# A change to a kernel

A Trainium2 kernel in raw Bass. Each change is traced through the code before it is run; then its result is given, and at the end why.

## The inputs

From the reference program:

~~~python
kernel_name = 'mk_recurrent_d1_jaxref_r8_b316b1'
~~~

The reference program's inputs, by name, type and shape:

~~~text
L0_attn_u: float32 [4, 256, 256]
L0_attn_W_in: float32 [1156, 256]
L0_attn_W_conv: float32 [640, 1, 4]
L0_attn_b_conv: float32 [640]
L0_attn_dt_bias: float32 [4]
L0_attn_A_log: float32 [4]
L0_attn_D: float32 [4]
L0_attn_norm_w: float32 [512]
L0_attn_W_out: float32 [256, 512]
L0_ffn_wg: float32 [256, 8]
L0_ffn_fc1_w: float32 [8, 256, 1024]
L0_ffn_fc1_b: float32 [8, 1024]
L0_ffn_fc2_w: float32 [8, 1024, 256]
L0_ffn_fc2_b: float32 [8, 256]
~~~

## The kernel

This version passes the check below. Parts that the changes do not touch are left out, as marked.

~~~python
from contextlib import ExitStack
import concourse.bass as bass
from concourse import mybir
F32 = mybir.dt.float32
BF16 = mybir.dt.bfloat16
I32 = mybir.dt.int32
U32 = mybir.dt.uint32
F16 = mybir.dt.float16
ALU = mybir.AluOpType
ACT = mybir.ActivationFunctionType
AX_X = mybir.AxisListType.X
P = 128
TAPS = 4
EPS = 1e-5
XN_SCALE = 1024.0
GATE_SCALE = 4096.0
TINY = 2.0 ** -43
EXP1 = float(1 << 23)
DROPPED = float(1 << 20)
def layer(nc, x, w_in_t, w_small, head_params, channel_params, w_out_t,
          fc1_w, fc1_b, fc2_w, fc2_b, out):
    TOKENS, DM = x.shape
    KD = DM // P
    TILES = TOKENS // P
    HEADS = head_params.shape[1] // 3
    DI = w_out_t.shape[0]
    HT = DI // P
    STATE = (w_in_t.shape[1] - 2 * DI - HEADS) // 2
    EXPERTS, _, HIDDEN = fc1_w.shape
    FT = HIDDEN // P
    CHOICES = 2
    Q = CHOICES * TILES
    CAP = CHOICES * TOKENS // EXPERTS
    CH = CAP // P
    PARTS = 2
    SPAN = 512
    SPANS = TOKENS // SPAN
    SEQ = 256
    SEQS = TOKENS // SEQ
    NSMALL = HEADS + EXPERTS
    CTILES = HT + 1
    NX = CTILES * SPANS
    EARLY = CTILES
    NCONV = 7
    assert HT == HEADS and STATE == 64 and CH == 2 and KD == 2
    xn_dram = nc.dram_tensor("xn_rows", [TOKENS, PARTS * DM], F16).ap()
    moe_dram = nc.dram_tensor("moe_rows", [TOKENS, DM], F32).ap()
    decay_dram = nc.dram_tensor("decay_rows", [TILES * HEADS, P], F32).ap()
    with ExitStack() as ctx:
        def sb(name, shape, dt=F32):
            return ctx.enter_context(nc.sbuf_tensor(name, shape, dt))
        def sem(name):
            return ctx.enter_context(nc.semaphore(name))
        bank = [ctx.enter_context(nc.psum_tensor(f"bank{i}", [P, 512], F32)) for i in range(8)]
# ... lines 55 to 57 left out
        win = sb("win", [P, KD, w_in_t.shape[1]])
# ... lines 59 to 62 left out
        wout = sb("wout", [P, HT, DM])
# ... lines 64 to 71 left out
        ones = sb("ones", [P, P])
# ... lines 73 to 108 left out
        gsum = sb("gsum", [P, SEQ])
        rms = sb("rms", [P, 3, TILES])
# ... lines 111 to 124 left out
        to_half = sb("to_half", [P, EXPERTS])
        fc1_back = sb("fc1_back", [P, EXPERTS])
        eo = sb("eo", [P, 2, CH, DM])
        nothing = sb("nothing", [P, 2])
        zeros = eo[:, :, :, :].rearrange("p u h c -> p (u h c)")
        xn = hid[:, 0, :, :].rearrange("p f s -> p (f s)").rearrange("p (t c) -> p t c", c=DM)
        onehot = hid[:, 1, :, :].rearrange("p f s -> p (f s)").bitcast(F16).rearrange("p (q s) -> p q s", q=Q)
        x_tok = xn_t[:, :, :].rearrange("p k t -> p (k t)")[:, 0:2 * HT * P].rearrange(
            "p (c h l) -> p c h l", c=2, h=HT)
        s_out = win[:, :, :].rearrange("p k c -> p (k c)")[:, 0:TILES * (DM + 1)].rearrange(
            "p (t c) -> p t c", t=TILES)
        was_xh = xh[:, :, :, :].rearrange("p t a c -> p (t a c)").bitcast(F32)
        g = was_xh[:, 0:HT * SEQ].rearrange("p (h l) -> p h l", h=HT)
        gsq = was_xh[:, HT * SEQ:2 * HT * SEQ].rearrange("p (h l) -> p h l", h=HT)
        g_last = w1s[:, 0, 0, :, :].rearrange("p k f -> p (k f)").bitcast(F32).rearrange("p (h l) -> p h l", h=HT)
        gs = [g] * (SEQS - 1) + [g_last]
        def rows_of(a):
            return a.rearrange("p k f -> p (k f)").rearrange("p (t c) -> p t c", c=DM)
        moe, x_again, moe_s = rows_of(w1[:, 0, :, :]), rows_of(w1[:, 1, :, :]), w2[:, 0, :, :]
        x_loaded = [sem(f"x_loaded{i}") for i in range(2)]
# ... lines 145 to 159 left out
        dve_steps = sem("dve_steps")
# ... lines 161 to 216 left out
        mix_ready = sem("mix_ready")
        xt_psum = sem("xt_psum")
        xt_ready = sem("xt_ready")
        y_psum = sem("y_psum")
        y_read = sem("y_read")
        g_ready = sem("g_ready")
        gsq_ready = sem("gsq_ready")
        gsum_half = sem("gsum_half")
        b1_read = sem("b1_read")
        gsum_ready = sem("gsum_ready")
        s_psum = sem("s_psum")
        s_ready = sem("s_ready")
        x_reloaded = sem("x_reloaded")
        moe_loaded = [sem(f"moe_loaded{i}") for i in range(4)]
        moe_silu = sem("moe_silu")
        product_ready = sem("product_ready")
        out_ready = sem("out_ready")
        stored = sem("stored")
        x_v = x.rearrange("(t p) d -> p t d", p=P)
        xn_v = xn_dram.rearrange("(t p) d -> p t d", p=P)
        out_v = out.rearrange("(t p) d -> p t d", p=P)
        moe_v = moe_dram.rearrange("(t p) d -> p t d", p=P)
        win_v = w_in_t.rearrange("(k p) c -> p k c", p=P)
        w1_v = fc1_w.rearrange("e (k p) f -> e p k f", p=P)
        w2_v = fc2_w.rearrange("e (f p) d -> e p f d", p=P)
        decay_v = decay_dram.rearrange("(b r) l -> b (r l)", b=SEQS)
        HALF = TILES // 2
        E = EXPERTS
        dt_bias = heads[:, 0:HEADS]
        a_log = heads[:, HEADS:2 * HEADS]
        def d_skip(h):
            return heads[:, 2 * HEADS + h:2 * HEADS + h + 1]
        def tap(c, j):
            return taps[:, c * TAPS + j:c * TAPS + j + 1]
        def conv_bias(c):
            return chan[:, CTILES * TAPS + c:CTILES * TAPS + c + 1]
        def norm_w(h):
            return chan[:, CTILES * TAPS + CTILES + h:CTILES * TAPS + CTILES + h + 1]
        Z = [(m, n) for n in range(SPANS) for m in range(HT)]
        X = [(m, n) for n in range(SPANS) for m in [HT] + list(range(HT))]
        Z_BANK = [5, 6, 7, 4, 0, 1, 4, 0]
        X_BANK = [5, 6, 7]
        PROJ = ([("z", j) for j in range(6)] + [("x", 0), ("x", 1), ("x", 2), ("z", 6), ("z", 7)]
                + [("x", j) for j in range(3, NX)])
        WARM_UP = 14
        TRANSPOSED, FC1_BANKS, CB_BANK, Y_BANKS = 0, [1, 2, 3, 4], 5, [6, 7]
        S_BANKS = [Y_BANKS, Y_BANKS, [3, 4], Y_BANKS]
        NB1 = len(FC1_BANKS)
        FIRST_SUMS = bank[3][:, TILES * NSMALL:TILES * NSMALL + 2]
        B1_TOTALS = bank[3][:, TILES * NSMALL + 2:TILES * NSMALL + 2 + EXPERTS]
        TURNED = bank[3][0:TILES * HEADS, P:2 * P]
        TABLE = bank[2][:, P:P + CH * 4 * EXPERTS].rearrange("p (h j e) -> p h j e", h=CH, j=4)
        PRODUCTS = [(0, 0), (0, 1), (1, 0)]
        def proj_index(kind, j):
            return PROJ.index((kind, j)) + 1
        block = ctx.enter_context(nc.Block())
        @block.sync
        def _(sp):
            def load_w1(e):
                sp.dma_start(w1[:, e % 2, :, :], w1_v[e:e + 1].rearrange("e p k f -> (e p) k f")
                             ).then_inc(w1_loaded[e % 2], 16)
            def load_w2(e):
                sp.dma_start(w2[:, e % 3, :, :], w2_v[e:e + 1].rearrange("e p f d -> (e p) f d")
                             ).then_inc(w2_loaded[e % 3], 16)
                sp.dma_start(b2[:, e % 3, :], fc2_b[e:e + 1].to_broadcast([P, DM])).then_inc(b2_loaded[e % 3], 16)
            def load_decays(b):
                sp.dma_start(decays[:, :, :].rearrange("p h l -> p (h l)"),
                             decay_v[b:b + 1].to_broadcast([P, 2 * HEADS * P])).then_inc(decays_loaded, 16)
            for i in range(2):
                half = slice(i * HALF, (i + 1) * HALF)
                sp.dma_start(x_sb[:, half, :], x_v[:, half, :]).then_inc(x_loaded[i], 16)
            for n in range(2):
                c = slice(n * DI, DI if n == 0 else w_in_t.shape[1])
                sp.dma_start(win[:, :, c], win_v[:, :, c]).then_inc(win_loaded[n], 16)
            load_w1(0)
            load_w1(1)
            sp.wait_ge(zeros_ready, 1)
            for i in range(TOKENS // (4 * P)):
                dst = moe_dram[i * 4 * P:(i + 1) * 4 * P, :].rearrange("(p r) c -> p (r c)", p=P)
                sp.dma_start(dst, zeros).then_inc(moe_cleared, 16)
            load_w2(0)
            for i in range(2):
                half = slice(i * HALF, (i + 1) * HALF)
                sp.wait_ge(xn_split, (i + 1) * HALF)
                sp.dma_start(xn_v[:, half, :], xh[:, half, :, :].rearrange("p t a c -> p t (a c)")
                             ).then_inc(xn_stored, 16)
            load_w2(1)
            sp.dma_start(wout[:, :, :], w_out_t.rearrange("(h p) d -> p h d", p=P)).then_inc(wout_loaded, 16)
            load_w2(2)
            sp.wait_ge(w1_split, 1)
            load_w1(2)
            sp.wait_ge(decay_t_ready, 1)
            sp.dma_start(decay_dram, decay_t[:, :]).then_inc(decay_stored, 16)
            sp.wait_ge(decay_stored, 16)
            load_decays(0)
            sp.wait_ge(w1_split, 2)
            load_w1(3)
            for e in range(E):
                if e + 4 < E:
                    sp.wait_ge(w1_split, e + 3)
                    load_w1(e + 4)
                if e % 2 == 0 and e // 2 + 1 < SEQS:
                    sp.wait_ge(mix_scanned, 2 * HEADS * (e // 2 + 1))
                    load_decays(e // 2 + 1)
                if e == E - 3:
                    sp.wait_ge(w1_split, E)
                    sp.dma_start(x_again, x_v).then_inc(x_reloaded, 16)
                if e + 3 < E:
                    sp.wait_ge(fc2_psum, CH * (e + 1))
                    sp.wait_ge(eo_biased, CH * (e + 1))
                    load_w2(e + 3)
            for u in range(2):
                for h in range(CH):
                    sp.wait_ge(rows_scattered[u][h], 16 * E // 2)
            for i in range(4):
                t = slice(2 * i, 2 * i + 2)
                sp.dma_start(moe[:, t, :], moe_v[:, t, :]).then_inc(moe_loaded[i], 16)
            for i in range(4):
                t = slice(2 * i, 2 * i + 2)
                sp.wait_ge(out_ready, i + 1)
                sp.dma_start(out_v[:, t, :], moe[:, t, :]).then_inc(stored, 16)
            sp.wait_ge(stored, 64)
        @block.gpsimd
        def _(pool):
            G = nc.gpsimd
            G.memset(zeros, 0.0).then_inc(zeros_ready, 1)
            G.memset(ident_row[:, :], 0.0).then_inc(blanks_ready, 1)
            G.memset(ident16[:, :], 0.0).then_inc(blanks_ready, 1)
            G.memset(before16[:, :], 1.0).then_inc(blanks_ready, 1)
            pool.wait_ge(blanks_ready, 3)
            G.affine_select(out=ident[:, :], in_=ident[:, :], compare_op=ALU.not_equal, fill=1.0,
                            base=0, pattern=[[-1, P]], channel_multiplier=1).then_inc(masks_ready, 1)
            G.iota(prefer[:, :], pattern=[[-1, EXPERTS]], base=EXPERTS, channel_multiplier=0,
                   allow_small_or_imprecise_dtypes=True).then_inc(masks_ready, 1)
            G.affine_select(out=ident16[:, :], in_=ident16[:, :], compare_op=ALU.not_equal, fill=1.0,
                            base=0, pattern=[[-1, P]], channel_multiplier=1).then_inc(masks_ready, 1)
            G.affine_select(out=before16[:, :], in_=before16[:, :], compare_op=ALU.is_gt, fill=0.0,
                            base=0, pattern=[[1, P]], channel_multiplier=-1).then_inc(masks_ready, 1)
            G.memset(ones16[:, :], 1.0).then_inc(masks_ready, 1)
            G.memset(ones[:, :], 1.0).then_inc(masks_ready, 1)
            G.iota(slot_no[:, :], pattern=[[1, CAP]], base=0, channel_multiplier=0,
                   allow_small_or_imprecise_dtypes=True).then_inc(masks_ready, 1)
            G.iota(token_no[:, :], pattern=[[P, TILES]], base=1, channel_multiplier=1,
                   allow_small_or_imprecise_dtypes=True).then_inc(masks_ready, 1)
            G.memset(nothing[:, :], 0.0).then_inc(masks_ready, 1)
            for t in range(TILES):
                pool.wait_ge(xn_ready[t % 2], t // 2 + 1)
                G.tensor_copy(xh[:, t, 0, :], xn[:, t, :]).then_inc(xn_high, 1)
                pool.wait_ge(xn_high, t + 1)
                G.tensor_tensor(xh[:, t, 1, :], xn[:, t, :], xh[:, t, 0, :], ALU.subtract).then_inc(xn_split, 1)
                if t == 3:
                    pool.wait_ge(chan_loaded, 16)
                    G.tensor_scalar(taps[:, :], chan[:, 0:CTILES * TAPS], 1.0 / XN_SCALE, None, ALU.mult
                                    ).then_inc(taps_ready, 1)
                    pool.wait_ge(b1_loaded, 16)
                    G.tensor_tensor(b1_sq[:, :, :], b1[:, :, :], b1[:, :, :], ALU.mult).then_inc(b1_squared, 1)
            pool.wait_ge(decay_ready, 1)
            G.memset(decay[0:1, :, :, 0], 0.0).then_inc(decay_cut, 1)
            def gather(e):
                if e >= 2:
                    pool.wait_ge(slots_t_psum, e - 1)
                for h in range(CH):
                    G.indirect_dma_start(
                        out=slots[:, e % 2, h, :], out_offset=None, in_=xn_dram,
                        in_offset=bass.IndirectOffsetOnAxis(ap=gather_i[:, h, e:e + 1].bitcast(U32), axis=0),
                        bounds_check=TOKENS - 1, oob_is_err=False).then_inc(slots_loaded[e % 2], 16)
            pool.wait_ge(gathers_known, 1)
            pool.wait_ge(xn_stored, 32)
            gather(0)
            gather(1)
            gather(2)
            gather(3)
            pool.wait_ge(moe_cleared, 16 * TOKENS // (4 * P))
            pool.wait_ge(rows_known, 1)
            def scatter(e):
                u = e % 2
                for h in range(CH):
                    if e >= 1:
                        pool.wait_ge(rows_scattered[1 - u][h], 16 * ((e - 1) // 2 + 1))
                for h in range(CH):
                    pool.wait_ge(eo_ready, e * CH + h + 1)
                    G.indirect_dma_start(
                        out=moe_dram,
                        out_offset=bass.IndirectOffsetOnAxis(ap=row_i[:, h, e:e + 1].bitcast(U32), axis=0),
                        in_=eo[:, u, h, :], in_offset=None, bounds_check=TOKENS - 1,
                        oob_is_err=False, compute_op=ALU.add).then_inc(rows_scattered[u][h], 16)
            for e in range(E):
                if e + 4 < E:
                    gather(e + 4)
                scatter(e)
        @block.scalar
        def _(act):
            A = nc.scalar
            act.dma_start(wsmall[:, :, :], w_small.rearrange("(k p) c -> p k c", p=P)).then_inc(wsmall_loaded, 16)
            act.dma_start(heads[:, :], head_params[0:1, :].to_broadcast([P, 3 * HEADS])).then_inc(heads_loaded, 16)
            act.dma_start(chan[:, :], channel_params).then_inc(chan_loaded, 16)
            act.dma_start(b1[:, :, :], fc1_b).then_inc(b1_loaded, 16)
            def transposed(t):
                act.wait_ge(xn_t_psum, t + 1)
                A.copy(xn_t[:, :, t * P:(t + 1) * P],
                       bank[t % 2][:, 0:KD * P].rearrange("p (k c) -> p k c", k=KD)).then_inc(xn_t_ready, 1)
# ... lines 418 to 427 left out
            def square_w1(e):
                act.wait_ge(w1_loaded[e % 2], 16 * (e // 2 + 1))
                junk = w1s[:, e % 2, 0, :, :].rearrange("p k f -> p (k f)")
                A.activation(junk, w1[:, e % 2, :, :].rearrange("p k f -> p (k f)"), ACT.Square,
                             accum_out=squares[:, e:e + 1]).then_inc(w1_squared, 1)
            def high_w1(e):
                act.wait_ge(scales_ready, max(e, 1))
                act.wait_ge(w1_squared, e + 1)
                A.activation(w1s[:, e % 2, 0, :, :].rearrange("p k f -> p (k f)"),
                             w1[:, e % 2, :, :].rearrange("p k f -> p (k f)"), ACT.Copy,
                             scale=to_half[:, e:e + 1]).then_inc(w1_high, 1)
# ... lines 439 to 446 left out
            def silu_z(j):
                m, n = Z[j]
                act.wait_ge(proj_psum, proj_index("z", j))
                A.activation(zs[:, m, n * SPAN:(n + 1) * SPAN], bank[Z_BANK[j]][:, :], ACT.Silu,
                             scale=1.0 / XN_SCALE).then_inc(z_ready, 1)
# ... lines 452 to 459 left out
            def conv_silu(j):
                m, n = X[j]
                act.wait_ge(conv_ready, j + 1)
                dst = bc[:, n * SPAN:(n + 1) * SPAN] if m == HT else xc[:, m, n * SPAN:(n + 1) * SPAN]
                A.activation(dst, conv[:, j % NCONV, :], ACT.Silu, bias=conv_bias(m)).then_inc(conv_read, 1)
                if m == HT:
                    act.wait_ge(conv_read, j + 1)
# ... lines 467 to 485 left out
            for h in range(HT):
                A.activation(wout[:, h, :], wout[:, h, :], ACT.Copy, scale=norm_w(h)).then_inc(wout_scaled, 1)
            A.activation(nothing[:, 1:2], nothing[:, 0:1], ACT.Gelu)
            def gelus(e):
# ... lines 490 to 496 left out
            def copy_x(b):
                if b == 0:
                    act.wait_ge(proj_psum, len(PROJ))
                else:
                    act.wait_ge(y_psum, 2 * b)
                for c in range(2):
                    act.wait_ge(xt_psum, 2 * b + c + 1)
                    for h in range(HT):
                        A.activation(x_tok[:, c, h, :], bank[Y_BANKS[c]][:, h * P:(h + 1) * P], ACT.Copy,
                                     scale=dt_sb[:, 2 * b + c, h:h + 1]).then_inc(xt_ready, 1)
            def bias_rows(e):
                u = e % 2
                act.wait_ge(b2_loaded[e % 3], 16 * (e // 3 + 1))
                for h in range(CH):
                    if e >= 2:
                        act.wait_ge(rows_scattered[u][h], 16 * (e // 2))
                    A.activation(eo[:, u, h, :], b2[:, e % 3, :], ACT.Copy, scale=slot_gate[:, h, e:e + 1]
                                 ).then_inc(eo_biased, 1)
            def square_g(b):
                if b:
                    act.wait_ge(gsum_ready, b)
                for i in range(2):
                    act.wait_ge(g_ready, 2 * b + i + 1)
                    A.square(gsq[:, 2 * i:2 * i + 2, :], gs[b][:, 2 * i:2 * i + 2, :]).then_inc(gsq_ready, 1)
            def copy_s(b, chunks=(0, 1)):
                for c in chunks:
                    act.wait_ge(s_psum, 2 * b + c + 1)
                    A.copy(s_out[:, 2 * b + c, :], bank[S_BANKS[b][c]][:, 0:DM + 1]).then_inc(s_ready, 1)
            def silu_moe(i):
                t = slice(2 * i, 2 * i + 2)
                act.wait_ge(moe_loaded[i], 16)
                A.activation(moe_s[:, t, :], moe[:, t, :], ACT.Silu).then_inc(moe_silu, 1)
            gelus(0)
            square_w1(2)
            first_tap(6)
            first_tap(7)
            act.wait_ge(moe_cleared, 16 * TOKENS // (4 * P))
# ... lines 534 to 551 left out
                if e + 3 < E:
                    square_w1(e + 3)
                if e + 1 < E:
                    bias_rows(e + 1)
                if e % 2 == 1 and e < E - 1:
                    square_g(e // 2)
            copy_x(SEQS - 1)
            A.activation(nothing[:, 1:2], nothing[:, 0:1], ACT.Silu)
            square_g(SEQS - 1)
            copy_s(SEQS - 2)
            silu_moe(0)
            silu_moe(1)
            copy_s(SEQS - 1, (0,))
            silu_moe(2)
            silu_moe(3)
            copy_s(SEQS - 1, (1,))
        @block.vector
        def _(dve):
            V = nc.vector
            chained = [0]
            def step(ins):
                chained[0] += 1
                ins.then_inc(dve_steps, 1)
            def link(ins):
                step(ins)
                dve.wait_ge(dve_steps, chained[0])
            def stats(i):
                dve.wait_ge(x_loaded[i], 16)
                for t in range(i * HALF, (i + 1) * HALF):
                    step(V.bn_stats(bn[:, t, :], x_sb[:, t, :]))
                dve.wait_ge(dve_steps, chained[0])
                for t in range(i * HALF, (i + 1) * HALF):
                    step(V.bn_aggr(mv[:, t, :], bn[:, t, :]))
                dve.wait_ge(dve_steps, chained[0])
                half = slice(i * HALF, (i + 1) * HALF)
                V.tensor_scalar(stat[:, 9, half], mv[:, half, 1], EPS, None, ALU.add).then_inc(var_ready, 1)
            def normalise(i):
                half = slice(i * HALF, (i + 1) * HALF)
# ... lines 590 to 602 left out
            def over_e(a):
                return a.unsqueeze(2).to_broadcast([P, a.shape[1], EXPERTS])
# ... lines 605 to 615 left out
            def r(ins):
                r_count[0] += 1
                ins.then_inc(router_steps, 1)
            def d(ins):
                d_count[0] += 1
                ins.then_inc(dt_steps, 1)
            def after_r():
                dve.wait_ge(router_steps, r_count[0])
            def after_d():
                dve.wait_ge(dt_steps, d_count[0])
# ... lines 626 to 713 left out
            def power(to, exponents, slope, at_zero):
                return V.tensor_scalar(to.bitcast(I32), exponents.bitcast(I32), slope * EXP1,
                                       float(127 + at_zero) * EXP1, ALU.mult, ALU.add)
# ... lines 717 to 728 left out
            def scales(e):
                one = slice(e, e + 1)
                dve.wait_ge(sums_psum, e)
                V.tensor_scalar(sums[:, one], bank[TRANSPOSED][:, 0:1], b1_total[:, one], TINY, ALU.add, ALU.max
                                ).then_inc(sums_read, 1)
                dve.wait_ge(sums_read, e)
                link(V.tensor_scalar(exps[:, one].bitcast(U32), sums[:, one].bitcast(U32), 24, None,
                                     ALU.logical_shift_right))
                step(power(to_half[:, one], exps[:, one], -1.0, 77))
                link(power(fc1_back[:, one], exps[:, one], 1.0, -77 - 10))
                dve.sem_inc(scales_ready, 1)
            def low_w1(e):
                dve.wait_ge(w1_high, e + 1)
                V.scalar_tensor_tensor(w1s[:, e % 2, 1, :, :].rearrange("p k f -> p (k f)"),
                                       w1[:, e % 2, :, :].rearrange("p k f -> p (k f)"), to_half[:, e:e + 1],
                                       w1s[:, e % 2, 0, :, :].rearrange("p k f -> p (k f)"),
                                       ALU.mult, ALU.subtract).then_inc(w1_split, 1)
            def convolve(js):
                for d in range(1, TAPS):
                    for j in js:
                        m, n = X[j]
                        src = bank[X_BANK[j % 3]][:, :].rearrange("p (b l) -> p b l", l=SEQ)
                        acc = conv[:, j % NCONV, :].rearrange("p (b l) -> p b l", l=SEQ)
                        if d == 1:
                            dve.wait_ge(tap_ready, j + 1)
                        else:
                            dve.wait_ge(conv_steps, 2 * js[0] + (d - 2) * len(js) + js.index(j) + 1)
                        V.scalar_tensor_tensor(acc[:, :, d:], src[:, :, 0:SEQ - d], tap(m, TAPS - 1 - d),
                                               acc[:, :, d:], ALU.mult, ALU.add
                                               ).then_inc(conv_steps if d < TAPS - 1 else conv_ready, 1)
            after_r()
            V.tensor_tensor(hotpay[:, :, :, :], hot[:, :, :].unsqueeze(2).to_broadcast([P, Q, 4, EXPERTS]),
# ... lines 761 to 781 left out
            def turn_slots(e):
                dve.wait_ge(slots_t_psum, e + 1)
                V.tensor_copy(slots_t[:, e % 2, :, :, :].rearrange("p a k s -> p (a k s)"),
                              bank[TRANSPOSED][:, :].bitcast(F16)).then_inc(slots_t_ready, 1)
            def scan_mix(b):
                dve.wait_ge(decays_loaded, 16 * (b + 1))
                if b:
                    dve.wait_ge(y_psum, 2 * b)
                for h in range(HEADS):
                    V.tensor_tensor_scan(mix0[:, h, :], decays[:, h, :], ident_row[:, :], 0.0, ALU.mult, ALU.add
                                         ).then_inc(mix_scanned, 1)
                    V.tensor_tensor_scan(mix1[:, h, :], decays[:, h, P:SEQ], ident_row[:, 0:P], 0.0,
                                         ALU.mult, ALU.add).then_inc(mix_scanned, 1)
            def finish_mix(b):
                dve.wait_ge(cb_psum, b + 1)
                dve.wait_ge(mix_scanned, 2 * HEADS * (b + 1))
                V.tensor_tensor(mix0[:, :, :], mix0[:, :, :],
                                bank[CB_BANK][:, 0:SEQ].unsqueeze(1).to_broadcast([P, HEADS, SEQ]), ALU.mult
                                ).then_inc(mix_ready, 1)
                V.tensor_tensor(mix1[:, :, :], mix1[:, :, :],
                                bank[CB_BANK][:, SEQ:SEQ + P].unsqueeze(1).to_broadcast([P, HEADS, P]), ALU.mult
                                ).then_inc(mix_ready, 1)
            def gated(b):
                now = slice(b * SEQ, (b + 1) * SEQ)
                g = gs[b]
                if 0 < b < SEQS - 1:
                    dve.wait_ge(s_psum, 2 * b)
                for i in range(2):
                    dve.wait_ge(y_psum, 2 * b + i + 1)
                    for h in (2 * i, 2 * i + 1):
                        V.scalar_tensor_tensor(g[:, h, :], xc[:, h, now], d_skip(h),
                                               bank[Y_BANKS[i]][:, (h % 2) * SEQ:(h % 2 + 1) * SEQ],
                                               ALU.mult, ALU.add).then_inc(y_read, 1)
                    two = slice(2 * i, 2 * i + 2)
                    dve.wait_ge(y_read, b * HT + 2 * i + 2)
                    V.tensor_tensor(g[:, two, :], g[:, two, :], zs[:, two, now], ALU.mult).then_inc(g_ready, 1)
            def sum_heads(b):
                dve.wait_ge(gsq_ready, 2 * b + 2)
                V.tensor_tensor(gsq[:, 0:2, :], gsq[:, 0:2, :], gsq[:, 2:4, :], ALU.add).then_inc(gsum_half, 1)
                dve.wait_ge(gsum_half, b + 1)
                if b:
                    dve.wait_ge(s_psum, 2 * b)
                V.tensor_tensor(gsum[:, :], gsq[:, 0, :], gsq[:, 1, :], ALU.add).then_inc(gsum_ready, 1)
            def expert_rows(e):
                u = e % 2
                dve.wait_ge(eo_biased, CH * (e + 1))
                dve.wait_ge(dve_steps, chained[0])
                for h in range(CH):
                    dve.wait_ge(fc2_psum, e * CH + h + 1)
                    V.scalar_tensor_tensor(eo[:, u, h, :], bank[FC1_BANKS[h]][:, 0:DM], slot_gate[:, h, e:e + 1],
                                           eo[:, u, h, :], ALU.mult, ALU.add).then_inc(eo_ready, 1)
            def normalise_rows(first, end):
                dve.wait_ge(s_ready, end)
                ms, y_, t_ = (rms[:, k, first:end] for k in range(3))
                link(V.tensor_scalar(ms, s_out[:, first:end, DM], 1.0 / DI, EPS, ALU.mult, ALU.add))
                link(V.tensor_scalar(y_.bitcast(U32), ms.bitcast(U32), 1, None, ALU.logical_shift_right))
                link(V.tensor_scalar(y_.bitcast(I32), y_.bitcast(I32), -1.0, float(0x5F3759DF), ALU.mult, ALU.add))
                for _ in range(3):
                    link(V.tensor_tensor(t_, y_, y_, ALU.mult))
                    link(V.scalar_tensor_tensor(t_, t_, -0.5, ms, ALU.mult, ALU.mult))
                    link(V.scalar_tensor_tensor(y_, t_, 1.5, y_, ALU.add, ALU.mult))
                for t in range(first, end):
                    step(V.tensor_scalar(s_out[:, t, 0:DM], s_out[:, t, 0:DM], rms[:, 1, t:t + 1], None, ALU.mult))
            turn_slots(0)
            convolve([3])
            link(V.tensor_scalar(row_t[:, :, :], table[:, :, 0, :], 0.0, DROPPED, ALU.is_equal, ALU.mult))
            V.scalar_tensor_tensor(row_i[:, :, :], table[:, :, 0, :], -1.0, row_t[:, :, :], ALU.add, ALU.add
                                   ).then_inc(rows_known, 1)
            link(V.tensor_tensor(slot_gate[:, :, :], table[:, :, 1, :], table[:, :, 2, :], ALU.add))
            link(V.tensor_tensor(slot_gate[:, :, :], slot_gate[:, :, :], table[:, :, 3, :], ALU.add))
            V.tensor_scalar(slot_gate[:, :, :], slot_gate[:, :, :], 1.0 / GATE_SCALE, None, ALU.mult
                            ).then_inc(gates_known, 1)
# ... lines 854 to 858 left out
            dve.wait_ge(gates_known, 1)
            for e in range(E):
                b = e // 2
                if e % 2 == 1 and e < E - 1:
                    finish_mix(b)
                if e + 2 < E:
                    scales(e + 2)
                if e % 2 == 1 and e < E - 1:
                    gated(b)
                if e == 0:
                    convolve([8, 9])
                    scan_mix(0)
                if e + 2 < E:
                    low_w1(e + 2)
                    turn_slots(e + 2)
                if e == E - 2:
                    scan_mix(b)
                if e == E - 1:
                    finish_mix(b)
                if e % 2 == 1 and e < E - 1:
                    sum_heads(b)
                expert_rows(e)
                if e % 2 == 1 and b + 2 < SEQS:
                    scan_mix(b + 1)
            normalise_rows(0, 4)
            gated(SEQS - 1)
            sum_heads(SEQS - 1)
            normalise_rows(4, 6)
            def multiply(i):
                t = slice(2 * i, 2 * i + 2)
                dve.wait_ge(moe_silu, i + 1)
                V.tensor_tensor(moe[:, t, :], s_out[:, t, 0:DM], moe_s[:, t, :], ALU.mult).then_inc(product_ready, 1)
            def add_x(i):
                t = slice(2 * i, 2 * i + 2)
                dve.wait_ge(product_ready, i + 1)
                V.tensor_tensor(moe[:, t, :], moe[:, t, :], x_again[:, t, :], ALU.add).then_inc(out_ready, 1)
            dve.wait_ge(dve_steps, chained[0])
            dve.wait_ge(x_reloaded, 16)
            for i in range(3):
                multiply(i)
                add_x(i)
            normalise_rows(6, 8)
            dve.wait_ge(dve_steps, chained[0])
            multiply(3)
            add_x(3)
        @block.tensor
        def _(pe):
            T = nc.tensor
            pe.wait_ge(zeros_ready, 1)
            for _ in range(WARM_UP):
                T.matmul(bank[7][:, 0:P], zeros[:, 0:P], zeros[:, 0:P], start=True, stop=True)
            pe.wait_ge(masks_ready, 1)
            def small_products(t):
                pe.wait_ge(xn_t_ready, t + 1)
                for k in range(KD):
                    last = T.matmul(bank[3][:, t * NSMALL:(t + 1) * NSMALL], xn_t[:, k, t * P:(t + 1) * P],
                                    wsmall[:, k, :], start=(k == 0), stop=(k == KD - 1))
                return last
            def transposes(i):
                for t in range(i * HALF, (i + 1) * HALF):
                    pe.wait_ge(xn_ready[t % 2], t // 2 + 1)
                    if t >= 2:
                        pe.wait_ge(xn_t_ready, t - 1)
                    for k in range(KD):
                        last = T.transpose(bank[t % 2][:, k * P:(k + 1) * P], xn[:, t, k * P:(k + 1) * P], ident[:, :])
                    last.then_inc(xn_t_psum, 1)
                    if t == 2:
                        pe.wait_ge(wsmall_loaded, 16)
                    if t >= i * HALF + 2:
                        small_products(t - 2)
                small_products((i + 1) * HALF - 2)
                return small_products((i + 1) * HALF - 1)
            Z_BEFORE = {4: ("t", 8), 5: ("t", 8), 6: ("z", 3), 7: ("z", 4)}
            def project(kind, j):
                m, n = (Z if kind == "z" else X)[j]
                pe.wait_ge(win_loaded[0 if kind == "z" else 1], 16)
                pe.wait_ge(xn_t_ready, (n + 1) * HALF)
                if kind == "z" and j in Z_BEFORE:
                    what, count = Z_BEFORE[j]
                    pe.wait_ge(xn_t_ready if what == "t" else z_ready, count if what == "t" else count + 1)
                if kind == "x":
                    if j < 3:
                        pe.wait_ge(z_ready, j + 1)
                    else:
                        pe.wait_ge(conv_ready, j - 2)
                c = m * P if kind == "z" else DI + m * P
                dst = bank[Z_BANK[j] if kind == "z" else X_BANK[j % 3]]
                for k in range(KD):
                    last = T.matmul(dst[:, :], win[:, k, c:c + P], xn_t[:, k, n * SPAN:(n + 1) * SPAN],
                                    start=(k == 0), stop=(k == KD - 1))
                last.then_inc(proj_psum, 1)
            def place_products():
                pe.wait_ge(hot_ready, 1)
                T.matmul(bank[2][:, 0:Q * EXPERTS], before16[:, :], hot[:, :, :].rearrange("p q e -> p (q e)"),
                         start=True, stop=False)
                for n in range(Q - 1):
                    dst = bank[2][:, (n + 1) * EXPERTS:Q * EXPERTS].rearrange("p (q e) -> p q e", e=EXPERTS)
                    last = T.matmul(dst, ones16[:, :],
                                    hot[:, n, :].unsqueeze(1).to_broadcast([P, Q - 1 - n, EXPERTS]),
                                    start=False, stop=(n == Q - 2))
                last.then_inc(place_psum, 1)
            def table_products():
                pe.wait_ge(hotpay_ready, 1)
# ... lines 962 to 969 left out
            def first_squares():
                pe.wait_ge(exp_in_ready, 2)
                pe.wait_ge(w1_squared, 2)
                pe.wait_ge(b1_summed, 1)
                T.matmul(FIRST_SUMS, ones[:, :], squares[:, 0:2], start=True, stop=True)
                T.matmul(B1_TOTALS, ones[:, :], b1_sum[:, :], start=True, stop=True).then_inc(sums_psum, 1)
            def weight_squares(e):
                pe.wait_ge(w1_squared, e + 1)
                T.matmul(bank[TRANSPOSED][:, 0:1], ones[:, :], squares[:, e:e + 1], start=True, stop=True
                         ).then_inc(sums_psum, 1)
            def turn_decays():
                pe.wait_ge(decay_cut, 1)
                pe.wait_ge(sums_read, 1)
                T.transpose(TURNED, decay[:, :, :, :].rearrange("p b h c -> p (b h c)"), ident[:, :]).then_inc(decay_psum, 1)
            def turn_slots(e):
                pe.wait_ge(slots_loaded[e % 2], 32 * (e // 2 + 1))
                if e == 0:
                    pe.wait_ge(masks_ready, 3)
                    pe.wait_ge(z_ready, 8)
                else:
                    pe.wait_ge(slots_t_ready, e)
                    if e >= 2:
                        pe.wait_ge(sums_read, e)
                dst = bank[TRANSPOSED][:, :].bitcast(F16)
                for h in range(CH):
                    for k in range(PARTS * KD):
                        last = T.transpose(dst[:, k * CAP + h * P:k * CAP + (h + 1) * P],
                                           slots[:, e % 2, h, k * P:(k + 1) * P], ident16[:, :])
                last.then_inc(slots_t_psum, 1)
            def fc1(e, tiles):
                pe.wait_ge(slots_t_ready, e + 1)
                pe.wait_ge(w1_split, e + 1)
                for f in tiles:
                    if f >= NB1:
                        pe.wait_ge(hid_ready, e * FT + f - NB1 + 1)
                    elif e >= 2 and f < CH:
                        pe.wait_ge(eo_ready, (e - 2) * CH + f + 1)
                    elif e:
                        pe.wait_ge(hid_ready, (e - 1) * FT + f + NB1 + 1)
                    dst = bank[FC1_BANKS[f % NB1]][:, 0:CAP]
                    for k in range(KD):
                        for a, b in PRODUCTS:
                            last = T.matmul(dst, w1s[:, e % 2, a, k, f * P:(f + 1) * P], slots_t[:, e % 2, b, k, :],
                                            start=(k == 0 and (a, b) == PRODUCTS[0]),
                                            stop=(k == KD - 1 and (a, b) == PRODUCTS[-1]))
                    last.then_inc(fc1_psum, 1)
            def fc2(e, h):
                pe.wait_ge(w2_loaded[e % 3], 16 * (e // 3 + 1))
# ... lines 1018 to 1023 left out
                for f in range(FT):
                    last = T.matmul(dst, hid[:, e % 2, f, rows], w2[:, e % 3, f, :], start=(f == 0), stop=(f == FT - 1))
                last.then_inc(fc2_psum, 1)
            def channels(b):
                now, later = slice(b * SEQ, (b + 1) * SEQ), slice(b * SEQ + P, (b + 1) * SEQ)
                n = b * SEQ // SPAN
                pe.wait_ge(c_moved[n], 16)
                pe.wait_ge(conv_read, (n + 1) * CTILES)
                if b == 0:
                    pe.wait_ge(conv_ready, NX)
                else:
                    pe.wait_ge(mix_ready, 2 * b)
                T.matmul(bank[CB_BANK][:, 0:SEQ], bc[0:STATE, b * SEQ:b * SEQ + P], c_low[:, now],
                         start=True, stop=True)
                T.matmul(bank[CB_BANK][:, SEQ:SEQ + P], bc[0:STATE, later], c_low[:, later],
                         start=True, stop=True).then_inc(cb_psum, 1)
                for c in range(2):
                    if b == SEQS - 1:
                        pe.wait_ge(y_read, HT * b)
                    elif b:
                        pe.wait_ge(s_ready, 2 * (b - 1) + c + 1)
                    for h in range(HT):
                        last = T.transpose(bank[Y_BANKS[c]][:, h * P:(h + 1) * P],
                                           xc[:, h, b * SEQ + c * P:b * SEQ + (c + 1) * P], ident[:, :])
                    last.then_inc(xt_psum, 1)
            def mixed(b):
                pe.wait_ge(xt_ready, 2 * HT * (b + 1))
                pe.wait_ge(mix_ready, 2 * b + 2)
                for h in range(HEADS):
                    dst = bank[Y_BANKS[h // 2]][:, (h % 2) * SEQ:(h % 2 + 1) * SEQ]
                    T.matmul(dst, x_tok[:, 0, h, :], mix0[:, h, :], start=True, stop=False)
                    last = T.matmul(dst[:, P:SEQ], x_tok[:, 1, h, :], mix1[:, h, :], start=False, stop=True)
                    if h % 2:
                        last.then_inc(y_psum, 1)
            def out_proj(b):
                pe.wait_ge(wout_scaled, HT)
                pe.wait_ge(g_ready, 2 * b + 2)
                for c in range(2):
                    tokens = slice(c * P, (c + 1) * P)
                    dst = bank[S_BANKS[b][c]]
                    for h in range(HT):
                        T.matmul(dst[:, 0:DM], gs[b][:, h, tokens], wout[:, h, :],
                                 start=(h == 0), stop=(h == HT - 1))
                    pe.wait_ge(gsum_ready, b + 1)
                    T.matmul(dst[:, DM:DM + 1], gsum[:, tokens], ones[:, 0:1],
                             start=True, stop=True).then_inc(s_psum, 1)
            transposes(0)
            project("z", 0)
            project("z", 1)
            transposes(1).then_inc(small_psum, 1)
            for j in (2, 3, 4):
                project("z", j)
            pe.wait_ge(masks_ready, 6)
            place_products()
            first_squares()
# ... lines 1079 to 1091 left out
            fc1(0, range(FT))
            turn_slots(1)
            project("x", 6)
            project("x", 7)
            for e in range(E):
                if e + 1 < E:
                    fc1(e + 1, range(CH))
                    if e + 2 < E:
                        weight_squares(e + 2)
                    fc1(e + 1, range(CH, FT))
                if e == 0:
                    for j in (8, 9):
                        project("x", j)
                if e % 2 == 1 and e < E - 1:
                    mixed(e // 2)
                if e + 2 < E:
                    turn_slots(e + 2)
                for h in range(CH):
                    fc2(e, h)
                if e % 2 == 0:
                    channels(e // 2)
                elif e < E - 3:
                    out_proj(e // 2)
            mixed(SEQS - 1)
            out_proj(SEQS - 2)
            out_proj(SEQS - 1)
def kernel(**inputs):
    import numpy as np
    import concourse.bacc as bacc
    from concourse.bass_utils import run_bass_kernel_spmd
    a = {k.split("_", 2)[2]: np.asarray(v) for k, v in inputs.items()}
    di, heads, taps = a["W_out"].shape[1], a["A_log"].shape[0], a["W_conv"].shape[2]
    w_in_t = np.ascontiguousarray(a["W_in"].T)
    small0 = w_in_t.shape[1] - heads
    ctiles = a["W_conv"].shape[0] // P
    channels = np.concatenate([
        a["W_conv"].reshape(ctiles, P, taps).transpose(1, 0, 2).reshape(P, ctiles * taps),
        a["b_conv"].reshape(ctiles, P).T, a["norm_w"].reshape(di // P, P).T], axis=1)
    e, hidden = a["fc1_b"].shape
    arrays = {
        "x": a["u"].reshape(-1, a["u"].shape[-1]),
        "w_in_t": w_in_t,
        "w_small": np.concatenate([w_in_t[:, small0:], a["wg"]], axis=1),
        "head_params": np.concatenate([a["dt_bias"], a["A_log"], a["D"]])[None],
        "channel_params": channels,
        "w_out_t": a["W_out"].T,
        "fc1_w": a["fc1_w"],
        "fc1_b": a["fc1_b"].reshape(e, hidden // P, P).transpose(2, 0, 1),
        "fc2_w": a["fc2_w"],
        "fc2_b": a["fc2_b"],
    }
    arrays = {k: np.ascontiguousarray(v) for k, v in arrays.items()}
    nc = bacc.Bacc("TRN2", target_bir_lowering=False, num_devices=1)
    args = [nc.dram_tensor(k, v.shape, mybir.dt.from_np(v.dtype), kind="ExternalInput").ap() for k, v in arrays.items()]
    args.append(nc.dram_tensor("out", arrays["x"].shape, F32, kind="ExternalOutput").ap())
    layer(nc, *args)
    r = run_bass_kernel_spmd(nc, [arrays], core_ids=[0])
    return r.results[0]["out"].reshape(a["u"].shape)
~~~

## The check

Each version is built for the chip and then run in the instruction-level simulator with its race detector on. The run must end, and the outputs must be finite and agree with the reference within bounds. A version can fail by a data race, a semaphore race, a deadlock, NaN or inf, wrong values, a read of memory that it has not written, or a refusal by the build. The simulator fills memory that was never written with NaN and refuses most reads of bytes that still belong to an earlier tile.

## Change 1, to the kernel above

~~~diff
--- before.py
+++ after.py
@@ -131,8 +131,7 @@
         onehot = hid[:, 1, :, :].rearrange("p f s -> p (f s)").bitcast(F16).rearrange("p (q s) -> p q s", q=Q)
         x_tok = xn_t[:, :, :].rearrange("p k t -> p (k t)")[:, 0:2 * HT * P].rearrange(
             "p (c h l) -> p c h l", c=2, h=HT)
-        s_out = win[:, :, :].rearrange("p k c -> p (k c)")[:, 0:TILES * (DM + 1)].rearrange(
-            "p (t c) -> p t c", t=TILES)
+        s_out = win[:, :, :].rearrange("p k c -> p (k c)")[:, 0:4 * DM].rearrange("p (t c) -> p t c", c=DM)
         was_xh = xh[:, :, :, :].rearrange("p t a c -> p (t a c)").bitcast(F32)
         g = was_xh[:, 0:HT * SEQ].rearrange("p (h l) -> p h l", h=HT)
         gsq = was_xh[:, HT * SEQ:2 * HT * SEQ].rearrange("p (h l) -> p h l", h=HT)
@@ -224,12 +223,15 @@
         gsum_half = sem("gsum_half")
         b1_read = sem("b1_read")
         gsum_ready = sem("gsum_ready")
+        rows_summed = sem("rows_summed")
+        sums_taken = sem("sums_taken")
         s_psum = sem("s_psum")
         s_ready = sem("s_ready")
         x_reloaded = sem("x_reloaded")
         moe_loaded = [sem(f"moe_loaded{i}") for i in range(4)]
         moe_silu = sem("moe_silu")
         product_ready = sem("product_ready")
+        early_out = sem("early_out")
         out_ready = sem("out_ready")
         stored = sem("stored")
         x_v = x.rearrange("(t p) d -> p t d", p=P)
@@ -263,6 +265,7 @@
         S_BANKS = [Y_BANKS, Y_BANKS, [3, 4], Y_BANKS]
         NB1 = len(FC1_BANKS)
         FIRST_SUMS = bank[3][:, TILES * NSMALL:TILES * NSMALL + 2]
+        ROW_SUMS = bank[CB_BANK][:, SEQ + P:SEQ + P + TILES]
         B1_TOTALS = bank[3][:, TILES * NSMALL + 2:TILES * NSMALL + 2 + EXPERTS]
         TURNED = bank[3][0:TILES * HEADS, P:2 * P]
         TABLE = bank[2][:, P:P + CH * 4 * EXPERTS].rearrange("p (h j e) -> p h j e", h=CH, j=4)
@@ -333,7 +336,10 @@
                 sp.dma_start(moe[:, t, :], moe_v[:, t, :]).then_inc(moe_loaded[i], 16)
             for i in range(4):
                 t = slice(2 * i, 2 * i + 2)
-                sp.wait_ge(out_ready, i + 1)
+                if i < 2:
+                    sp.wait_ge(early_out, i + 1)
+                else:
+                    sp.wait_ge(out_ready, i - 1)
                 sp.dma_start(out_v[:, t, :], moe[:, t, :]).then_inc(stored, 16)
             sp.wait_ge(stored, 64)
         @block.gpsimd
@@ -404,6 +410,11 @@
                 if e + 4 < E:
                     gather(e + 4)
                 scatter(e)
+            pool.wait_ge(x_reloaded, 16)
+            for i in range(2):
+                t = slice(2 * i, 2 * i + 2)
+                pool.wait_ge(product_ready, 2 * i + 2)
+                G.tensor_tensor(moe[:, t, :], moe[:, t, :], x_again[:, t, :], ALU.add).then_inc(early_out, 1)
         @block.scalar
         def _(act):
             A = nc.scalar
@@ -518,10 +529,10 @@
                 for i in range(2):
                     act.wait_ge(g_ready, 2 * b + i + 1)
                     A.square(gsq[:, 2 * i:2 * i + 2, :], gs[b][:, 2 * i:2 * i + 2, :]).then_inc(gsq_ready, 1)
-            def copy_s(b, chunks=(0, 1)):
-                for c in chunks:
+            def copy_s(b):
+                for c in range(2):
                     act.wait_ge(s_psum, 2 * b + c + 1)
-                    A.copy(s_out[:, 2 * b + c, :], bank[S_BANKS[b][c]][:, 0:DM + 1]).then_inc(s_ready, 1)
+                    A.copy(s_out[:, 2 * b + c, :], bank[S_BANKS[b][c]][:, 0:DM]).then_inc(s_ready, 1)
             def silu_moe(i):
                 t = slice(2 * i, 2 * i + 2)
                 act.wait_ge(moe_loaded[i], 16)
@@ -558,13 +569,8 @@
             copy_x(SEQS - 1)
             A.activation(nothing[:, 1:2], nothing[:, 0:1], ACT.Silu)
             square_g(SEQS - 1)
-            copy_s(SEQS - 2)
-            silu_moe(0)
-            silu_moe(1)
-            copy_s(SEQS - 1, (0,))
-            silu_moe(2)
-            silu_moe(3)
-            copy_s(SEQS - 1, (1,))
+            for i in range(4):
+                silu_moe(i)
         @block.vector
         def _(dve):
             V = nc.vector
@@ -820,7 +826,7 @@
                 V.tensor_tensor(gsq[:, 0:2, :], gsq[:, 0:2, :], gsq[:, 2:4, :], ALU.add).then_inc(gsum_half, 1)
                 dve.wait_ge(gsum_half, b + 1)
                 if b:
-                    dve.wait_ge(s_psum, 2 * b)
+                    dve.wait_ge(rows_summed, 2 * b)
                 V.tensor_tensor(gsum[:, :], gsq[:, 0, :], gsq[:, 1, :], ALU.add).then_inc(gsum_ready, 1)
             def expert_rows(e):
                 u = e % 2
@@ -830,18 +836,33 @@
                     dve.wait_ge(fc2_psum, e * CH + h + 1)
                     V.scalar_tensor_tensor(eo[:, u, h, :], bank[FC1_BANKS[h]][:, 0:DM], slot_gate[:, h, e:e + 1],
                                            eo[:, u, h, :], ALU.mult, ALU.add).then_inc(eo_ready, 1)
-            def normalise_rows(first, end):
-                dve.wait_ge(s_ready, end)
-                ms, y_, t_ = (rms[:, k, first:end] for k in range(3))
-                link(V.tensor_scalar(ms, s_out[:, first:end, DM], 1.0 / DI, EPS, ALU.mult, ALU.add))
+            def row_scales(b):
+                dve.wait_ge(rows_summed, 2 * b + 2)
+                ms, y_, t_ = (rms[:, k, 2 * b:2 * b + 2] for k in range(3))
+                V.tensor_scalar(ms, ROW_SUMS[:, 2 * b:2 * b + 2], 1.0 / DI, EPS, ALU.mult, ALU.add
+                                ).then_inc(sums_taken, 1)
+                dve.wait_ge(sums_taken, b + 1)
                 link(V.tensor_scalar(y_.bitcast(U32), ms.bitcast(U32), 1, None, ALU.logical_shift_right))
                 link(V.tensor_scalar(y_.bitcast(I32), y_.bitcast(I32), -1.0, float(0x5F3759DF), ALU.mult, ALU.add))
                 for _ in range(3):
                     link(V.tensor_tensor(t_, y_, y_, ALU.mult))
                     link(V.scalar_tensor_tensor(t_, t_, -0.5, ms, ALU.mult, ALU.mult))
                     link(V.scalar_tensor_tensor(y_, t_, 1.5, y_, ALU.add, ALU.mult))
-                for t in range(first, end):
-                    step(V.tensor_scalar(s_out[:, t, 0:DM], s_out[:, t, 0:DM], rms[:, 1, t:t + 1], None, ALU.mult))
+            def multiply(i):
+                dve.wait_ge(moe_silu, i + 1)
+                if i < 2:
+                    dve.wait_ge(s_ready, 2 * i + 2)
+                for c in range(2):
+                    t = 2 * i + c
+                    if i >= 2:
+                        dve.wait_ge(s_psum, t + 1)
+                    rows = s_out[:, t, :] if i < 2 else bank[S_BANKS[i][c]][:, 0:DM]
+                    V.scalar_tensor_tensor(moe[:, t, :], rows, rms[:, 1, t:t + 1], moe_s[:, t, :],
+                                           ALU.mult, ALU.mult).then_inc(product_ready, 1)
+            def add_x(i):
+                t = slice(2 * i, 2 * i + 2)
+                dve.wait_ge(product_ready, 2 * i + 2)
+                V.tensor_tensor(moe[:, t, :], moe[:, t, :], x_again[:, t, :], ALU.add).then_inc(out_ready, 1)
             turn_slots(0)
             convolve([3])
             link(V.tensor_scalar(row_t[:, :, :], table[:, :, 0, :], 0.0, DROPPED, ALU.is_equal, ALU.mult))
@@ -865,14 +886,14 @@
                     scales(e + 2)
                 if e % 2 == 1 and e < E - 1:
                     gated(b)
+                if e % 2 == 0 and e:
+                    row_scales(b - 1)
                 if e == 0:
                     convolve([8, 9])
                     scan_mix(0)
                 if e + 2 < E:
                     low_w1(e + 2)
                     turn_slots(e + 2)
-                if e == E - 2:
-                    scan_mix(b)
                 if e == E - 1:
                     finish_mix(b)
                 if e % 2 == 1 and e < E - 1:
@@ -880,26 +901,17 @@
                 expert_rows(e)
                 if e % 2 == 1 and b + 2 < SEQS:
                     scan_mix(b + 1)
-            normalise_rows(0, 4)
+                if e == E - 2:
+                    scan_mix(b)
             gated(SEQS - 1)
             sum_heads(SEQS - 1)
-            normalise_rows(4, 6)
-            def multiply(i):
-                t = slice(2 * i, 2 * i + 2)
-                dve.wait_ge(moe_silu, i + 1)
-                V.tensor_tensor(moe[:, t, :], s_out[:, t, 0:DM], moe_s[:, t, :], ALU.mult).then_inc(product_ready, 1)
-            def add_x(i):
-                t = slice(2 * i, 2 * i + 2)
-                dve.wait_ge(product_ready, i + 1)
-                V.tensor_tensor(moe[:, t, :], moe[:, t, :], x_again[:, t, :], ALU.add).then_inc(out_ready, 1)
-            dve.wait_ge(dve_steps, chained[0])
+            multiply(0)
+            multiply(1)
+            row_scales(SEQS - 1)
             dve.wait_ge(x_reloaded, 16)
-            for i in range(3):
-                multiply(i)
-                add_x(i)
-            normalise_rows(6, 8)
-            dve.wait_ge(dve_steps, chained[0])
+            multiply(2)
             multiply(3)
+            add_x(2)
             add_x(3)
         @block.tensor
         def _(pe):
@@ -1033,6 +1045,7 @@
                     pe.wait_ge(conv_ready, NX)
                 else:
                     pe.wait_ge(mix_ready, 2 * b)
+                    pe.wait_ge(sums_taken, b)
                 T.matmul(bank[CB_BANK][:, 0:SEQ], bc[0:STATE, b * SEQ:b * SEQ + P], c_low[:, now],
                          start=True, stop=True)
                 T.matmul(bank[CB_BANK][:, SEQ:SEQ + P], bc[0:STATE, later], c_low[:, later],
@@ -1062,11 +1075,15 @@
                     tokens = slice(c * P, (c + 1) * P)
                     dst = bank[S_BANKS[b][c]]
                     for h in range(HT):
-                        T.matmul(dst[:, 0:DM], gs[b][:, h, tokens], wout[:, h, :],
-                                 start=(h == 0), stop=(h == HT - 1))
-                    pe.wait_ge(gsum_ready, b + 1)
-                    T.matmul(dst[:, DM:DM + 1], gsum[:, tokens], ones[:, 0:1],
-                             start=True, stop=True).then_inc(s_psum, 1)
+                        last = T.matmul(dst[:, 0:DM], gs[b][:, h, tokens], wout[:, h, :],
+                                        start=(h == 0), stop=(h == HT - 1))
+                    last.then_inc(s_psum, 1)
+            def row_sums(b):
+                pe.wait_ge(gsum_ready, b + 1)
+                pe.wait_ge(mix_ready, 2 * b + 2)
+                for c in range(2):
+                    T.matmul(ROW_SUMS[:, 2 * b + c:2 * b + c + 1], gsum[:, c * P:(c + 1) * P], ones[:, 0:1],
+                             start=True, stop=True).then_inc(rows_summed, 1)
             transposes(0)
             project("z", 0)
             project("z", 1)
@@ -1098,6 +1115,8 @@
                     fc1(e + 1, range(CH))
                     if e + 2 < E:
                         weight_squares(e + 2)
+                    if e % 2 == 0 and e:
+                        row_sums(e // 2 - 1)
                     fc1(e + 1, range(CH, FT))
                 if e == 0:
                     for j in (8, 9):
@@ -1114,6 +1133,7 @@
                     out_proj(e // 2)
             mixed(SEQS - 1)
             out_proj(SEQS - 2)
+            row_sums(SEQS - 1)
             out_proj(SEQS - 1)
 def kernel(**inputs):
     import numpy as np
~~~

### Trace

1. Hunks in order.
 - `s_out` (over `win`) shrinks to 4*DM columns, four tiles.
 - New semaphores are `rows_summed`, `sums_taken` and `early_out`.
 - `ROW_SUMS` is bank 5, columns 384:392.
 - SP store waits: `early_out` for i=0,1 and `out_ready` i-1 for i=2,3.
 - Pool gains two adds into `moe` from `x_again`.
 - `copy_s` copies DM columns. The ACT tail loses its copies and keeps four `silu_moe`.
 - `sum_heads` waits on `rows_summed`.
 - `normalise_rows` becomes `row_scales(b)`. `multiply` fuses the scale and reads PSUM for i>=2. `add_x` counts by two.
 - The DVE loop gains `row_scales(b - 1)` at even e>0. `scan_mix(3)` moves after `expert_rows(6)`. The tail is reordered.
 - `channels` waits `sums_taken`. `out_proj` loses its sum column. `row_sums` is added at PE e=2,4,6 and in the tail.

2. Sizes. S_BANKS has four entries and SP loads `moe` in four pairs, so SEQS=4, TILES=8, TOKENS=1024. KD=2 gives DM=256. CH=2 gives CAP=256 and E=8. HT=HEADS=4 gives DI=512. `win` rows hold 2*(1024+128+4)=2312 columns. `s_out` takes 1024, less than the 2056 it took before. It is indexed by 2b+c for b=0,1 only, so t=0..3. The tail no longer calls `copy_s` for b=2,3, and `rows = s_out[:, t, :] if i < 2` stays in range. The early `copy_s` calls are in the left-out ACT lines. `channels` waits `s_ready` up to 4, which those calls must supply.

3. Does `ROW_SUMS` overlap the CB data? CB writes columns 0:256 and 256:384, and the sums use 384:392 of 512. A start=True matmul clears the bank's written bits but, as the Trainium skill's PSUM page says, not its data. No group in bank 5 is left open, because every matmul there has both start and stop. Column 2b therefore survives the start in column 2b+1.

4. Bank 5 collisions between PE and DVE. `row_sums(0)` at PE e=2 waits `gsum_ready` 1 and `mix_ready` 2, so both reads of `finish_mix(0)` are over. `row_scales(0)` waits `rows_summed` 2 and then reads. The next PE write is `channels(1)`, behind `pe.wait_ge(sums_taken, b)` with 1. The increment is attached to the reading instruction. Middle trip: `row_sums(2)` at e=6 waits `mix_ready` 6, `row_scales(2)` reads at `rows_summed` 6, and `channels(3)` waits `sums_taken` 3. Last trip: `row_sums(3)` waits `mix_ready` 8, `row_scales(3)` waits 8, and nothing writes the bank later. The earlier projection use of bank 5 (x 9) ends before `channels(0)` through `conv_ready` NX. Disjoint in time throughout.

5. Can the new waits form a cycle? At e=2, DVE does `scales(4)`, then `row_scales(0)`. PE must do `fc1(3, range(2))`, needing `w1_split` 4, `slots_t_ready` 4 and `eo_ready` 3 and 4. All come from DVE e=1. `weight_squares(4)` already feeds `scales(4)`. Then `row_sums(0)` needs `sum_heads(0)`, also DVE e=1. At e=6 the wait for `gsum_ready` 3 is new in the loop, where it used to be in the tail. But `fc1(7, range(2))` just ahead waits `eo_ready` 11 and 12, set by `expert_rows(5)`, which DVE issues after `sum_heads(2)`. So that wait asks for nothing later. `channels(3)` needs `sums_taken` 3, set at DVE e=6 before `expert_rows(6)`. No cycle forms.

6. `gsum` reuse. `sum_heads(b)` waits `rows_summed` 2b. For b=3 that is 6, both matmuls of `row_sums(2)`. The readers of the old contents are finished before the write.

7. `s_psum` used to imply that `gsum_ready` had passed. Is an ordering on `g` lost? `gated(b)` overwrites `g`, which ACT's `square_g(b-1)` and PE's `out_proj(b-1)` read. The PE side: `s_psum` 2b comes with the last head matmul of chunk 1, after all `g` reads. The ACT side: DVE itself ran `sum_heads(b-1)`, whose `gsq_ready` 2b wait covers both squares. For b=3 `g_last` is separate storage. Its slot's last PE reader is fc1(6), ahead of the `mixed(3)` that raises `y_psum` 7. The order holds without the removed implication.

8. `scan_mix(3)` moved. It waits `decays_loaded` 64 and `y_psum` 6. SP issues the fourth load after `mix_scanned` 24, met by `scan_mix(2)` at e=3. Its largest `mix_scanned` wait is 24, so nobody but `finish_mix(3)` at e=7 needs 32. `expert_rows(6)` does not need the scan, and `mixed(3)` is in the PE tail. Harmless.

9. `row_scales` chain. The first instruction reads one PSUM tensor and writes `ms`. `dve.wait_ge(sums_taken, b + 1)` orders the shift, and each later op is linked through `dve_steps`. Calls are b=0,1,2 at e=2,4,6, and 3 in the tail, each filling `rms[:, :, 2b:2b+2]`. All eight scales exist before `multiply` reads them: b=0,1,2 from the loop, and b=3 just before `multiply(2)` and `multiply(3)`. The last link waits on the final `y_`, so the stale [P,1] operand that the Trainium skill's VectorE page warns of cannot arise.

10. `multiply` operands. For i<2 it takes two SBUF tensors, for i>=2 one PSUM and one SBUF, within the one-PSUM-input rule. Waits: t=4 needs `s_psum` 5 and t=7 needs 8. `out_proj` gives exactly two per b, eight in all. Banks for i=2 are 3 and 4, for i=3 they are 6 and 7. PE may be writing 6 or 7 while DVE reads 3 or 4, and bank 7 while DVE reads 6: different banks. No PE work follows `out_proj(3)`. Its write to 6 and 7 waits `g_ready` 8, past the `y_read` of `gated(3)`. Whether banks 3 and 4 are free of `gelus` reads rests partly on left-out fc2 lines, but the first writers `out_proj(2)` have the same guards as earlier.

11. `moe` in the tail. ACT reads `moe` for silu, and DVE overwrites after `moe_silu` i+1. Without `copy_s(2)`, could `silu_moe(0)` write `w2[:, 0]` too early? fc2(6) is that slot's last reader. `square_g(3)` waits `g_ready` 8, which follows `y_psum` 8, and PE issues `mixed(3)` after fc2(6), with matmuls completing in order. Covered.

12. Pool adds. Inputs and output are SBUF float32, legal on that engine. `x_reloaded` 16 covers `x_again`. `product_ready` 2 and 4 are reached after tiles 0,1 and 2,3, all increments from DVE in order. DVE touches tiles 4..7 afterwards, so the regions are disjoint. `moe_loaded` needs scatters that Pool has already issued, so Pool cannot block its own supply.

13. Stores. i=0,1 wait `early_out` 1,2. i=2,3 wait `out_ready` 1,2, from `add_x(2)` and `add_x(3)` after `product_ready` 6 and 8. Each count has one source. `stored` ends at 64.

14. Values. `rows*scale*silu` equals the old scale followed by product, and the sum over heads and partitions is unchanged through `ones[:, 0:1]`. The Newton steps are the same.

15. Weighing. No fault was found in storage, counts, banks or cycles. The riskiest new access is `ROW_SUMS` in bank 5, shared with the CB products. `pe.wait_ge(mix_ready, 2 * b + 2)` closes it on one side and `pe.wait_ge(sums_taken, b)` on the other. The remaining doubt lies in left-out ACT and fc2 lines. The forecast is a pass.

Verdict before the run: it passes the check (chance of passing: 90 in 100).

### Result

The version passed the check.

## Why change 1 passed

A near version failed with a data race:

~~~text
PsumBankConflict: PSUM bank conflict (core 0): PE WRITE(bank5) and the earlier DVE READ(bank5) both use PSUM bank 5, partitions 0-31, and nothing orders them: the earlier instruction is DVE instruction #186 and engine PE is only synchronized with DVE instructions through #182.
Prior Instruction I-1083 : DVE TensorScalarPtr wait:S[rows_summed]>=2 out=[dt.float32@rms_set:[[24, 128], [1, 2]]] in=[dt.float32@bank5_set+384:[[512, 128], [1, 2]], 0.001953125, 0.00001] op0=AluOpType.mult reverse0=False op1=AluOpType.add reverse1=False apply_transpose=False is_tensor_scalar_addr=False is_scalar_tensor_tensor=False is_tensor_tensor_scan=False negate_second_output=False  update:S[dve_steps]++1
[cut]
~~~

From that version to this one:

~~~diff
--- before.py
+++ after.py
@@ -225,4 +225,5 @@
         gsum_ready = sem("gsum_ready")
         rows_summed = sem("rows_summed")
+        sums_taken = sem("sums_taken")
         s_psum = sem("s_psum")
         s_ready = sem("s_ready")
@@ -839,5 +840,7 @@
                 dve.wait_ge(rows_summed, 2 * b + 2)
                 ms, y_, t_ = (rms[:, k, 2 * b:2 * b + 2] for k in range(3))
-                link(V.tensor_scalar(ms, ROW_SUMS[:, 2 * b:2 * b + 2], 1.0 / DI, EPS, ALU.mult, ALU.add))
+                V.tensor_scalar(ms, ROW_SUMS[:, 2 * b:2 * b + 2], 1.0 / DI, EPS, ALU.mult, ALU.add
+                                ).then_inc(sums_taken, 1)
+                dve.wait_ge(sums_taken, b + 1)
                 link(V.tensor_scalar(y_.bitcast(U32), ms.bitcast(U32), 1, None, ALU.logical_shift_right))
                 link(V.tensor_scalar(y_.bitcast(I32), y_.bitcast(I32), -1.0, float(0x5F3759DF), ALU.mult, ALU.add))
@@ -1043,4 +1046,5 @@
                 else:
                     pe.wait_ge(mix_ready, 2 * b)
+                    pe.wait_ge(sums_taken, b)
                 T.matmul(bank[CB_BANK][:, 0:SEQ], bc[0:STATE, b * SEQ:b * SEQ + P], c_low[:, now],
                          start=True, stop=True)
@@ -1077,4 +1081,5 @@
             def row_sums(b):
                 pe.wait_ge(gsum_ready, b + 1)
+                pe.wait_ge(mix_ready, 2 * b + 2)
                 for c in range(2):
                     T.matmul(ROW_SUMS[:, 2 * b + c:2 * b + c + 1], gsum[:, c * P:(c + 1) * P], ones[:, 0:1],
~~~

The easiest place to break was bank 5, which holds both the CB products and `ROW_SUMS` at columns 384 to 391. `row_scales(0)` reads columns 384 and 385 on DVE at e=2. PE then writes the same bank in `channels(1)`, also at e=2. Different columns give no protection: the message objects to the bank and its partitions, and the Trainium skill's PSUM page sets the same rule by bank and quadrant.

What keeps it right is `.then_inc(sums_taken, 1)` on the reading instruction, with `pe.wait_ge(sums_taken, b)` before the CB matmuls.

The near version had neither. Its read updates only `dve_steps`, which no printed PE line waits on. `channels(1)` had `pe.wait_ge(mix_ready, 2 * b)`, an older DVE event. The message prints the DVE read #186 and says PE is synchronized only through #182. That count fits `sums_read` in `scales(4)`, whose wait is in PE's `turn_slots(4)`: three more DVE instructions of `scales(4)` follow, then the read. The PE write is not named; it is likely the first CB matmul of `channels(1)`.

The new `pe.wait_ge(mix_ready, 2 * b + 2)` in `row_sums` repeats an order that `mixed(b)`, earlier on PE, already waits for.

The trace in hindsight. The forecast was right. Step 4 decided it: it pairs the `row_scales` read with the next write in `channels` and closes it with `sums_taken` 1, 3 in the middle trip, and no later writer after b=3. All of these recount correctly. Step 3 is false in "every matmul there has both start and stop": bank 5 also takes the projections z 0 and x 0, 3, 6, 9, whose groups are two matmuls with `start=(k == 0), stop=(k == KD - 1)`. Each group closes, so the conclusion stands. Steps 2 and 10 rest partly on left-out lines: the early `copy_s` calls, and fc2 and gelus for banks 3 and 4. The pass settles both doubts for the simulator; a chip run is not run.

To carry over. When a small result is placed in spare columns of a PSUM bank that another engine's work reuses, check that the next PE write to that bank is ordered after the instruction that reads the result, for example by a wait on that instruction's increment or on that of a later compute instruction of the same engine, and not only after an older event of that engine.
